# A change to a kernel

A Trainium2 kernel in raw Bass. Each change is traced through the code before it is run; then its result is given, and at the end why.

## The inputs

From the reference program:

~~~python
kernel_name = 'mk_cond_resid_d4_seqx_r8_8d15ba'
~~~

The reference program's inputs, by name, type and shape:

~~~text
x: float32 [128, 32, 128]
cond_1024: float32 [128, 128]
L0_cond_W_f: float32 [128, 128]
L0_cond_b_f: float32 [128]
L0_cond_W_i: float32 [128, 128]
L0_cond_b_i: float32 [128]
L0_cond_W_h: float32 [128, 128]
L0_cond_b_h: float32 [128]
L1_cond_W_router: float32 [8, 256]
L1_cond_router_bias: float32 [8]
L1_cond_s_w1: float32 [2, 256, 128]
L1_cond_s_w3: float32 [2, 256, 128]
L1_cond_s_w2: float32 [2, 128, 256]
L1_cond_r_w1: float32 [8, 128, 128]
L1_cond_r_w2: float32 [8, 128, 128]
L2_cond_weight: float32 [128, 128]
L3_cond_base_layer: float32 [128, 128]
L3_cond_w1: float32 [128, 128]
L3_cond_b1: float32 [128]
L3_cond_w2: float32 [128, 2048]
L3_cond_b2: float32 [2048]
L3_cond_ln_g: float32 [128]
L3_cond_ln_b: float32 [128]
~~~

## The kernel

This version passes the check below. Parts that the changes do not touch are left out, as marked.

~~~python
from contextlib import ExitStack
import concourse.bass as bass
from concourse import mybir
F32 = mybir.dt.float32
F32R = mybir.dt.float32r
BF16 = mybir.dt.bfloat16
ALU = mybir.AluOpType
ACT = mybir.ActivationFunctionType
AX_X = mybir.AxisListType.X
P = 128
B, S = 128, 32
N = B * S
NE, NS = 8, 4
RANK = 8
# ... lines 15 to 18 left out
BANK = 512
TILES = ((0, 512), (512, 1024), (1536, 1024), (2560, 1024), (3584, 512))
NT = len(TILES)
T = 1024
# ... lines 23 to 25 left out
LAG = 3
NTT = N // P
GP = B // 16
V_BF, V_BI, V_BH, V_LNG, V_LNB, V_B1, V_B2 = 0, 1, 2, 3, 4, 5, 6
V_COLS = V_B2 + 2 * RANK
AHEAD = 3
UP, SIDE, XUP, XDOWN, DOWN = 0, NS, 2 * NS, 2 * NS + NE, 2 * NS + 2 * NE
SPLIT_BLOCKS = 2 * NS + NE
SPLITS = ((), (5, 6, 7, 8, 9, 10), (4, 5, 6, 7, 8, 9, 10),
          (2, 3, 4, 5, 6, 7, 8, 9, 10), (4, 5, 6, 7, 8, 9, 10))
# ... lines 36 to 42 stand in the diff
SIGMOID_AT = (9, 9, 9, 9, 9)
INITIAL_AT, SCALING_AT, ADD_AT, WEIGH_AT, HIDDEN_AT = (
# ... lines 45 to 53 stand in the diff
            USES.append(f"gates{_t}")
        if _t > 0 or _k >= NS:
            USES.append(f"z{_t}.{_k}")
        if _k < NS:
            USES.append(f"g{_t}.{_k}")
# ... lines 59 to 65 stand in the diff
            USES.append(f"logits{_t + 1}")
        if _k == SIGMOID_AT[_t] and _t + 2 < NT:
            USES += [f"f{_t + 2}", f"i{_t + 2}"]
        if _k == SIGMOID_AT[_t] + 1 and _t + 2 < NT:
            USES.append(f"c{_t + 2}")
USES += [f"mod{NT - 1}", f"rank{NT - 1}", f"last{NT - 1}"]
PAIRS = 3
PLACE = {name: (i % PAIRS, i // PAIRS) for i, name in enumerate(USES)}
UP_BANK, SIDE_BANK = slice(0, BANK), slice(BANK, 2 * BANK)
def build(nc, xT, w0, w1, w2, w3, cond, condT, wr, vec, rbias, outT, gates_dram):
    with ExitStack() as ctx:
        def sb(name, shape, dt=F32):
            return ctx.enter_context(nc.sbuf_tensor(name, shape, dt))
        def sem(name):
            return ctx.enter_context(nc.semaphore(name))
        X = sb("X", [P, N])
# ... lines 82 to 87 left out
        h_hi = sb("h_hi", [P, LAG, T], F32R)
        h_lo = sb("h_lo", [P, LAG, T], F32R)
# ... lines 90 to 106 left out
        w3_sb = sb("w3_sb", [P, P + 2 * P * RANK])
        XA = sb("XA", [P, T])
        XBT = sb("XBT", [P, T])
        g_rows = sb("g_rows", [P, 5, T])
        cond_sb = sb("cond_sb", [P, P])
        condT_sb = sb("condT_sb", [P, B])
        wr_sb = sb("wr_sb", [P, 2 * NE])
        vec_sb = sb("vec_sb", [P, V_COLS])
# ... lines 115 to 122 left out
        quarter = sb("quarter", [P, BT, S])
        cl_sb = sb("cl_sb", [P, NTT, NE])
        st6 = sb("st6", [P, 6])
        mv = sb("mv", [P, 2])
        rs = sb("rs", [P, 2])
        aeT = sb("aeT", [P, B])
# ... lines 129 to 134 stand in the diff
        red = sb("red", [P, 6, T // P])
        blank = Cb[:, 0:BANK // 2].bitcast(BF16)
        xm, um = (post[:, i * T:(i + 1) * T] for i in range(2))
        w1_raw = post[:, 0:SPLIT_BLOCKS * P]
        XB = X[:, TILES[LATE][0]:TILES[LATE][0] + T]
        gate_rows = [g_rows[:, e, :] for e in range(5)] + [w3_sb[:, P + i * T:P + (i + 1) * T] for i in range(2)]
        ROWS = len(gate_rows)
        assert AHEAD <= ROWS
        assert B * RANK == T and SPLIT_BLOCKS * P <= 2 * T == 2 * TILES[LATE][1]
# ... lines 144 to 157 left out
        layer0 = [Layer0(t) for t in range(NT)]
# ... lines 159 to 169 left out
        pair = [ctx.enter_context(nc.psum_tensor(f"pair{i}", [P, T], F32)) for i in range(PAIRS)]
        acc = ctx.enter_context(nc.psum_tensor("acc", [P, T], F32))
        cl_ps = acc[:, 0:NE]
        d_ps = acc[:, T - B:T]
        w0_in, w2_in, w3_in, wd_in = sem("w0_in"), sem("w2_in"), sem("w3_in"), sem("wd_in")
        w1_in = [sem(f"w1_in{i}") for i in range(2)]
        x_in = [sem(f"x_in{t}") for t in range(NT)]
        cond_in, vec_in, small_in, rbias_in = sem("cond_in"), sem("vec_in"), sem("small_in"), sem("rbias_in")
        blank_ready = sem("blank_ready")
        const_step, ident_ready, tile_mask = sem("const_step"), sem("ident_ready"), sem("tile_mask")
        scan_consts, own_ready, seeded = sem("scan_consts"), sem("own_ready"), sem("seeded")
        filled = [sem(f"pair_filled{i}") for i in range(PAIRS)]
        up_filled, up_drained = sem("up_filled"), sem("up_drained")
# ... lines 183 to 188 stand in the diff
        f_normed, f_padded, info = sem("f_normed"), sem("f_padded"), sem("info")
        init_scan, x_initial, scaling = sem("init_scan"), sem("x_initial"), sem("scaling")
        weighed, hidden, x1_ready = sem("weighed"), sem("hidden"), sem("x1_ready")
        x1_hi, x1_lo = sem("x1_hi"), sem("x1_lo")
        w1_rounded, w1_split = sem("w1_rounded"), sem("w1_split")
        route_step, gates_made = sem("route_step"), sem("gates_made")
        gates_out, gated = sem("gates_out"), sem("gated")
        gates_in = [sem(f"gates_in{e}") for e in range(NE)]
        chunk_done = sem("chunk_done")
        hid_hi, hid_lo = sem("hid_hi"), sem("hid_lo")
        h_added = sem("h_added")
        x0_rounded, x0_split = sem("x0_rounded"), sem("x0_split")
        w0_rounded, w0_split, wd_rounded, wd_split = (
            sem("w0_rounded"), sem("w0_split"), sem("wd_rounded"), sem("wd_split"))
        x2_ready, xm_ready, x3_ready, um_ready = sem("x2_ready"), sem("xm_ready"), sem("x3_ready"), sem("um_ready")
        y_out = sem("y_out")
        end_x2, end_xm, end_mod, end_mul, end_x3 = (
            sem(n) for n in ("end_x2", "end_xm", "end_mod", "end_mul", "end_x3"))
        end_rank, end_um, end_last, end_y = (sem(n) for n in ("end_rank", "end_um", "end_last", "end_y"))
        END = NT - 1
        END_N = TILES[END][1]
        END_PIECES = [(h, slice(h * END_N // 2, (h + 1) * END_N // 2)) for h in range(2)]
        def at(h):
            return slice(h * BANK, h * BANK + END_N // 2)
        def tile(buf, t):
            c0, n = TILES[t]
            return buf[:, c0:c0 + n]
        def by_batch(ap):
            return ap.rearrange("p (b s) -> p b s", s=S)
        def per_batch(tab, c0, n):
            return tab[:, c0 // S:(c0 + n) // S].unsqueeze(2).to_broadcast([P, n // S, S])
# ... lines 220 to 223 left out
        def wait_filled(eng, name):
            s, n = PLACE[name]
            eng.wait_ge(filled[s], n + 1)
            return pair[s], drained[s]
        def wait_drained(eng, name):
            s, n = PLACE[name]
            eng.wait_ge(drained[s], n + 1)
        def take_pair(pe, name):
            s, n = PLACE[name]
            if n > 0:
                pe.wait_ge(drained[s], n)
            return pair[s], filled[s]
# ... lines 236 to 241 left out
                eng.wait_ge(h_added, 16 * (t - 1))
        block = ctx.enter_context(nc.Block())
        @block.sync
        def _(sp):
            sp.dma_start(w0_sb[:, :], w0).then_inc(w0_in, 16)
            sp.dma_start(condT_sb[:, :], condT).then_inc(small_in, 16)
# ... lines 248 to 258 stand in the diff
            for t in range(NT):
                c0, n = TILES[t]
                at = gates_dram[NE * c0:NE * (c0 + n)]
                wait_drained(sp, f"gates{t}")
                sp.dma_start(at.rearrange("(r c) -> r c", c=P), gates_T[0:routes[t].w, :]).then_inc(gates_out, 16)
                sp.wait_ge(gates_out, 16 * (t + 1))
                for e in range(NE):
                    row = t * NE + e
                    if e >= AHEAD:
# ... lines 268 to 275 stand in the diff
                    wait_filled(sp, "xbT")
                    sp.dma_start(tile(X, LATE), tile(xT, LATE)).then_inc(x_in[LATE], 16)
                if t > 0:
                    wait_drained(sp, f"last{t - 1}")
                    sp.dma_start(tile(outT, t - 1), tile(X, t - 1)).then_inc(y_out, 16)
            for h, c in END_PIECES:
                sp.wait_ge(end_y, h + 1)
                sp.dma_start(tile(outT, END)[:, c], tile(X, END)[:, c]).then_inc(y_out, 16)
            sp.wait_ge(y_out, 16 * (NT + 1))
        @block.gpsimd
        def _(pool):
# ... lines 287 to 300 left out
            def seed(t):
                l, b0 = layer0[t], TILES[t][0] // S
                nc.gpsimd.tensor_copy(l.seeds.rearrange("p (b s) -> p b s", s=PAD)[:, :, 0:1],
                                      condT_sb[:, b0:b0 + l.nb].unsqueeze(2)).then_inc(seeded, 1)
            nc.gpsimd.memset(layer0[0].seeds, 0.0).then_inc(scan_consts, 1)
            nc.gpsimd.memset(layer0[0].fp, 0.0).then_inc(scan_consts, 1)
# ... lines 307 to 318 left out
            seed(1)
            nc.gpsimd.memset(own[:, :, :], 1.0).then_inc(own_ready, 1)
            pool.wait_ge(own_ready, 1)
            nc.gpsimd.affine_select(out=own[:, :, :], in_=own[:, :, :], compare_op=ALU.is_ge, fill=0.0,
                                    base=0, pattern=[[-RANK, 16], [0, S]], channel_multiplier=1).then_inc(own_ready, 1)
            pool.wait_ge(own_ready, 2)
            nc.gpsimd.affine_select(out=own[:, :, :], in_=own[:, :, :], compare_op=ALU.is_ge, fill=0.0,
                                    base=RANK - 1, pattern=[[RANK, 16], [0, S]],
                                    channel_multiplier=-1).then_inc(own_ready, 1)
            def add_hidden(t):
                pool.wait_ge(x_initial, t + 1)
                pool.wait_ge(hidden, t + 1)
                pool.dma_start(tile(X, t), layer0[t].F, accum_op=ALU.add).then_inc(h_added, 16)
            pool.wait_ge(wd_rounded, 2)
            pool.dma_start(wd_lo[:, :], wd_sb[:, :], accum_op=ALU.add).then_inc(wd_split, 16)
            for t in range(1, NT):
                if t + 1 < NT:
                    pool.wait_ge(init_scan, t + 1)
                    seed(t + 1)
                    add_hidden(t + 1)
        @block.scalar
        def _(a):
            a.dma_start(tile(X, 0), tile(xT, 0)).then_inc(x_in[0], 16)
            a.dma_start(vec_sb[:, :], vec).then_inc(vec_in, 16)
# ... lines 343 to 354 stand in the diff
            def reciprocal(t):
                l = layer0[t]
                a.wait_ge(gate_sum, t + 1)
                nc.scalar.activation(l.Sum[:, 0:l.n], l.Sum[:, 0:l.n], ACT.Ln).then_inc(log_sum, 1)
                a.wait_ge(log_sum, t + 1)
                nc.scalar.activation(l.Sum[:, 0:l.n], l.Sum[:, 0:l.n], ACT.Exp, scale=-1.0).then_inc(recip_sum, 1)
            def add_eps(t):
                l = layer0[t]
                a.wait_ge(f_normed, t + 1)
                nc.scalar.activation(l.steps(l.fp), l.steps(l.fp), ACT.Identity,
                                     bias=eps_c[:, 0:1]).then_inc(f_padded, 1)
            def scores(t):
                ps, read = wait_filled(a, f"logits{t}")
                nc.scalar.activation(routes[t].flat_S, ps[:, 0:routes[t].w], ACT.Sigmoid).then_inc(read, 1)
            def store_gates(t):
                ps, read = wait_filled(a, f"gates{t}")
                if t > 0:
                    a.wait_ge(gates_out, 16 * t)
                nc.scalar.copy(gates_T[0:routes[t].w, :], ps[0:routes[t].w, 0:P]).then_inc(read, 1)
            def activate(t, k):
                n = TILES[t][1]
                if t == 0 and k < NS:
                    a.wait_ge(up_filled, k + 1)
                    ps = pair[PLACE[f"g0.{k}"][0]][:, UP_BANK]
                    nc.scalar.activation(act[:, k, 0:n], ps, ACT.Silu).then_inc(up_drained, 1)
                    return
                ps, read = wait_filled(a, f"z{t}.{k}")
# ... lines 382 to 386 left out
                nc.scalar.activation(act[:, k % 4, 0:n], ps[:, 0:n], ACT.Silu if k < NS else ACT.Gelu).then_inc(read, 1)
            def round_hidden(t, k):
# ... lines 389 to 394 left out
                if c > LAG:
                    old = SPLIT_LIST[c - 1 - LAG]
                    a.wait_ge(chunk_done, old[0] * NK + old[1] + 1)
                i = (split_count(t, k) - 1) % LAG
                nc.scalar.copy(h_hi[:, i, 0:n], act[:, k % 4, 0:n]).then_inc(hid_hi, 1)
            def round_first_input(t):
                a.wait_ge(x_in[t], 16)
                if t > 2:
                    wait_filled(a, f"c{t - 1}")
                nc.scalar.copy(x0_hi[:, 0:TILES[t][1]], tile(X, t)).then_inc(x0_rounded, 1)
            def round_input(t):
                wait_x1(a, t)
                if t >= 3:
                    wait_filled(a, f"z{t - 2}.{NK - 1}")
                nc.scalar.copy(xs_hi[t % 2][:, 0:TILES[t][1]], tile(X, t)).then_inc(x1_hi, 1)
# ... lines 410 to 422 stand in the diff
                nc.scalar.copy(tile(X, t), ps[:, 0:n]).then_inc(read, 1)
            gates(0)
            a.preload_act_table_set("natural_log_exp_and_others")
            reciprocal(0)
            a.wait_ge(ln_var, 1)
# ... lines 428 to 440 stand in the diff
                if t + 1 < NT:
                    a.preload_act_table_set("natural_log_exp_and_others")
                    reciprocal(t + 1)
                a.preload_act_table_set("silu_and_others")
                for k in range(NS):
# ... lines 446 to 471 stand in the diff
                        if k in (7, 8):
                            round_w1(k - 7)
                        if k == 10:
                            a.wait_ge(wd_in, 16)
                            nc.scalar.copy(wd_hi[:, :], wd_sb[:, :]).then_inc(wd_rounded, 1)
                            nc.scalar.mul(wd_lo[:, :], wd_sb[:, :], -1.0).then_inc(wd_rounded, 1)
# ... lines 478 to 481 left out
                    if k == SIGMOID_AT[t] and t + 1 < NT:
                        a.preload_act_table_set("sigmoid_and_others")
                        scores(t + 1)
                        if t + 2 < NT:
                            gates(t + 2)
                        a.preload_act_table_set("gelu_and_others")
            ps = pair[PLACE[f"last{END}"][0]]
            for h, c in END_PIECES:
                a.wait_ge(end_last, h + 1)
                nc.scalar.copy(tile(X, END)[:, c], ps[:, at(h)]).then_inc(end_y, 1)
        @block.vector
        def _(v):
            nc.vector.memset(blank, 0.0).then_inc(blank_ready, 1)
            v.wait_ge(ident_ready, 1)
            nc.vector.tensor_reduce(fourth[:, :], ident[:, :].rearrange("p (t q) -> p q t", q=BT), AX_X,
                                    ALU.add).then_inc(fourth_ready, 1)
# ... lines 498 to 500 left out
            def modulation():
                v.wait_ge(small_in, 16 * 2)
                v.wait_ge(w2_in, 16)
                nc.vector.tensor_scalar(ysT[:, :], condT_sb[:, :], float(P) ** -0.5, None, ALU.mult).then_inc(mod_in, 1)
                nc.vector.tensor_tensor(wsq[:, :], w2_sb[:, 0:P], w2_sb[:, 0:P], ALU.mult).then_inc(mod_in, 1)
                nc.vector.tensor_tensor(w2_sb[:, P:2 * P], w2_sb[:, P:2 * P], ident[:, :], ALU.add).then_inc(w2_ready, 1)
                v.wait_ge(mod_in, 1)
                nc.vector.tensor_tensor(ysq[:, :], ysT[:, :], ysT[:, :], ALU.mult).then_inc(mod_in, 1)
                v.wait_ge(cond_in, 16)
                nc.vector.bn_stats(st6[:, :], cond_sb[:, :]).then_inc(ln_stats, 1)
                v.wait_ge(ln_stats, 1)
                nc.vector.bn_aggr(mv[:, :], st6[:, :]).then_inc(ln_var, 1)
            def sum_gates(t):
                l = layer0[t]
                wait_drained(v, f"f{t}")
                wait_drained(v, f"i{t}")
                nc.vector.scalar_tensor_tensor(out=l.Sum[:, 0:l.n], in0=l.F, scalar=EPS, in1=l.G[:, 0:l.n],
                                               op0=ALU.add, op1=ALU.add).then_inc(gate_sum, 1)
            def candidate(t):
                l = layer0[t]
                ps, read = wait_filled(v, f"c{t}")
                wait_drained(v, f"i{t}")
# ... lines 523 to 532 stand in the diff
                l = layer0[t]
                v.wait_ge(f_padded, t + 1)
                v.wait_ge(seeded, t + 1)
                v.wait_ge(info, t + 1)
                nc.vector.tensor_tensor_scan(l.Sum, l.fp, l.seeds, 0.0, ALU.mult, ALU.add).then_inc(init_scan, 1)
            def scan_scaling(t):
                l = layer0[t]
                nc.vector.tensor_tensor_scan(l.G[:, ::-1], l.fp[:, ::-1], l.ones[:, ::-1], 1.0, ALU.mult,
                                             ALU.add).then_inc(scaling, 1)
            def add_initial(t):
                l = layer0[t]
                v.wait_ge(init_scan, t + 1)
                nc.vector.tensor_tensor(by_batch(tile(X, t)), by_batch(tile(X, t)), l.steps(l.Sum),
                                        ALU.add).then_inc(x_initial, 1)
            def weigh(t):
                l = layer0[t]
                v.wait_ge(scaling, t + 1)
                nc.vector.tensor_tensor(by_batch(l.C), by_batch(l.C), l.steps(l.G), ALU.mult).then_inc(weighed, 1)
            def accumulate(t):
                l = layer0[t]
                v.wait_ge(weighed, t + 1)
                nc.vector.tensor_tensor_scan(l.F, l.mask, l.C, 0.0, ALU.mult, ALU.add).then_inc(hidden, 1)
            def first_residual(t):
                l = layer0[t]
                v.wait_ge(hidden, t + 1)
                v.wait_ge(x_initial, t + 1)
                nc.vector.tensor_tensor(tile(X, t), tile(X, t), l.F, ALU.add).then_inc(x1_ready, 1)
            def split_input(t):
                n = TILES[t][1]
                v.wait_ge(x1_hi, t)
                nc.vector.tensor_tensor(xs_lo[t % 2][:, 0:n], tile(X, t), xs_hi[t % 2][:, 0:n].bitcast(F32),
                                        ALU.subtract).then_inc(x1_lo, 1)
            def split_w1(i):
                v.wait_ge(w1_rounded, i + 1)
                c = w1_third(i)
                nc.vector.tensor_tensor(w1_lo[:, c], w1_raw[:, c], w1_hi[:, c].bitcast(F32),
                                        ALU.subtract).then_inc(w1_split, 1)
# ... lines 570 to 580 left out
            def best(r, one_hot, m, f):
                link(nc.vector.tensor_reduce(m, r.SEL, AX_X, ALU.max))
                link(nc.vector.tensor_tensor(one_hot, r.SEL, over_e(r, m), ALU.is_equal))
                link(nc.vector.tensor_tensor(one_hot, one_hot, each_t(r, rank_e[:, :]), ALU.mult))
                link(nc.vector.tensor_reduce(f, one_hot, AX_X, ALU.max))
                link(nc.vector.tensor_tensor(one_hot, one_hot, over_e(r, f), ALU.is_equal))
            def route_first(t):
                r = routes[t]
                wait_drained(v, f"logits{t}")
                link(nc.vector.tensor_tensor(r.SEL, r.S, each_t(r, rb_sb[:, :]), ALU.add))
                best(r, r.OH1, r.red[:, 0, :], r.red[:, 1, :])
            def route_second(t):
                r = routes[t]
                link(nc.vector.scalar_tensor_tensor(out=r.SEL, in0=r.OH1, scalar=-BIG, in1=r.SEL,
                                                    op0=ALU.mult, op1=ALU.add))
                best(r, r.OH2, r.red[:, 2, :], r.red[:, 3, :])
            def route_gates(t):
                r = routes[t]
                total, share, half = r.red[:, 4, :], r.red[:, 5, :], r.red[:, 0, :]
                link(nc.vector.tensor_tensor(r.OH1, r.OH1, r.OH2, ALU.add))
                link(nc.vector.tensor_tensor(r.TMP, r.S, r.OH1, ALU.mult))
                link(nc.vector.tensor_reduce(total, r.TMP, AX_X, ALU.add))
                beside(nc.vector.tensor_scalar(half, total, GATE_EPS, 0.5, ALU.is_le, ALU.mult))
                link(nc.vector.tensor_scalar(share, total, GATE_EPS, None, ALU.add))
                link(nc.vector.reciprocal(share, share))
                link(nc.vector.scalar_tensor_tensor(out=share, in0=total, scalar=GATE_EPS, in1=share,
                                                    op0=ALU.is_gt, op1=ALU.mult))
                beside(nc.vector.tensor_tensor(r.TMP, r.TMP, over_e(r, share), ALU.mult))
                link(nc.vector.tensor_tensor(r.OH1, r.OH1, over_e(r, half), ALU.mult))
                if t > 0:
                    wait_filled(v, f"gates{t - 1}")
                nc.vector.tensor_tensor(r.out, r.TMP, r.OH1, ALU.add).then_inc(gates_made, 1)
            def multiply(t, k):
                n = TILES[t][1]
                if t == 0 and k < NS:
                    v.wait_ge(up_drained, k + 1)
                    ps, read = wait_filled(v, f"g0.{k}")
                    nc.vector.scalar_tensor_tensor(out=act[:, k, 0:n], in0=ps[:, SIDE_BANK], scalar=0.5,
                                                   in1=act[:, k, 0:n], op0=ALU.mult, op1=ALU.mult).then_inc(read, 1)
# ... lines 620 to 622 left out
                if k >= NS:
                    e = k - NS
                    v.wait_ge(gates_in[e], 16 * (t + 1))
                    nc.vector.tensor_tensor(h, h, gate_rows[(t * NE + e) % ROWS][:, 0:n], ALU.mult).then_inc(gated, 1)
                    return
                ps, read = wait_filled(v, f"g{t}.{k}")
                nc.vector.scalar_tensor_tensor(out=h, in0=ps[:, 0:n], scalar=0.5, in1=h, op0=ALU.mult,
                                               op1=ALU.mult).then_inc(read, 1)
            def split_hidden(t, k):
                n = TILES[t][1]
                c = split_count(t, k)
                i = (c - 1) % LAG
                v.wait_ge(hid_hi, c)
                nc.vector.tensor_tensor(h_lo[:, i, 0:n], act[:, k % 4, 0:n], h_hi[:, i, 0:n].bitcast(F32),
                                        ALU.subtract).then_inc(hid_lo, 1)
            def split_first_input(t):
                n = TILES[t][1]
                v.wait_ge(x0_rounded, t - 1)
                nc.vector.tensor_tensor(x0_lo[:, 0:n], tile(X, t), x0_hi[:, 0:n].bitcast(F32),
                                        ALU.subtract).then_inc(x0_split, 1)
            def second_residual(t):
                c0, n = TILES[t]
# ... lines 645 to 647 left out
                nc.vector.scalar_tensor_tensor(out=tile(X, t), in0=acc[:, 0:n], scalar=0.25, in1=tile(X, t),
                                               op0=ALU.mult, op1=ALU.add).then_inc(x2_ready, 1)
            def modulate(t):
                c0, n = TILES[t]
                v.wait_ge(x2_ready, t + 1)
                nc.vector.tensor_tensor(by_batch(xm[:, 0:n]), by_batch(tile(X, t)), per_batch(ysT, c0, n),
                                        ALU.mult).then_inc(xm_ready, 1)
            def third_residual(t):
                c0, n = TILES[t]
                if t == 0:
                    v.wait_ge(d_ready, 1)
                ps, read = wait_filled(v, f"mod{t}")
                nc.vector.tensor_tensor(by_batch(xm[:, 0:n]), by_batch(ps[:, 0:n]), per_batch(dT, c0, n),
                                        ALU.mult).then_inc(read, 1)
                wait_drained(v, f"mod{t}")
                nc.vector.tensor_tensor(tile(X, t), tile(X, t), xm[:, 0:n], ALU.add).then_inc(x3_ready, 1)
            def mask_rank(t):
# ... lines 665 to 669 left out
                ps, read = wait_filled(v, f"rank{t}")
                nc.vector.tensor_tensor(um[:, 0:n].rearrange("p (g n) -> p g n", n=BANK),
                                        ps[:, 0:n].rearrange("p (g n) -> p g n", n=BANK),
                                        own[:, :, :].rearrange("p b s -> p (b s)").unsqueeze(1)
                                        .to_broadcast([P, n // BANK, BANK]), ALU.mult).then_inc(read, 1)
            modulation()
            sum_gates(0)
            candidate(0)
            v.wait_ge(tile_mask, 3)
            v.wait_ge(cl_full, 1)
            nc.vector.tensor_tensor(cl_sb[:, :, :], cl_ps.unsqueeze(1).to_broadcast([P, NTT, NE]),
                                    of_tile[:, :].unsqueeze(2).to_broadcast([P, NTT, NE]),
# ... lines 682 to 705 stand in the diff
                    normalise(t + 1)
                for k in range(NK):
                    if t > 0 and k == MOD_AT[t] + 1:
                        third_residual(t - 1)
                    if t > 0 and k == RANK_AT[t] + 1:
                        mask_rank(t - 1)
# ... lines 712 to 714 left out
                    if t == 0 and k == 2:
                        v.wait_ge(w0_rounded, 1)
                        nc.vector.tensor_tensor(w0_lo[:, :], w0_sb[:, :], w0_hi[:, :].bitcast(F32),
                                                ALU.subtract).then_inc(w0_split, 1)
                    if t > 0:
                        if k == 0:
                            second_residual(t - 1)
                        if k == 1:
                            modulate(t - 1)
# ... lines 724 to 730 stand in the diff
                        if k == SCALING_AT[t]:
                            scan_scaling(t + 1)
                        if k == ADD_AT[t]:
                            add_initial(t + 1)
                        if k == WEIGH_AT[t]:
                            weigh(t + 1)
# ... lines 737 to 755 left out
            c0, n = TILES[END]
            for h, c in END_PIECES:
                p0, pn = c0 + c.start, c.stop - c.start
                v.wait_ge(chunk_done, NT * NK)
                wait_filled(v, f"last{END - 1}")
                nc.vector.scalar_tensor_tensor(out=tile(X, END)[:, c], in0=acc[:, c], scalar=0.25, in1=tile(X, END)[:, c],
                                               op0=ALU.mult, op1=ALU.add).then_inc(end_x2, 1)
                v.wait_ge(end_x2, h + 1)
                nc.vector.tensor_tensor(by_batch(xm[:, c]), by_batch(tile(X, END)[:, c]), per_batch(ysT, p0, pn),
                                        ALU.mult).then_inc(end_xm, 1)
            ps = pair[PLACE[f"mod{END}"][0]]
            for h, c in END_PIECES:
                p0, pn = c0 + c.start, c.stop - c.start
                v.wait_ge(end_mod, h + 1)
                nc.vector.tensor_tensor(by_batch(xm[:, c]), by_batch(ps[:, at(h)]), per_batch(dT, p0, pn),
                                        ALU.mult).then_inc(end_mul, 1)
                v.wait_ge(end_mul, h + 1)
                nc.vector.tensor_tensor(tile(X, END)[:, c], tile(X, END)[:, c], xm[:, c], ALU.add).then_inc(end_x3, 1)
            ps = pair[PLACE[f"rank{END}"][0]]
            for h, c in END_PIECES:
                v.wait_ge(end_rank, h + 1)
                nc.vector.tensor_tensor(um[:, c], ps[:, at(h)], own[:, :, :].rearrange("p b s -> p (b s)")[:, c],
                                        ALU.mult).then_inc(end_um, 1)
        @block.tensor
        def _(pe):
            def pieces(n):
                return [slice(i, i + BANK) for i in range(0, n, BANK)]
            def split_product(ps, w_hi, w_lo, x_hi, x_lo, n, first=True, last=True, before_lo=None):
                for w, x in ((w_hi, x_hi), (w_lo, x_hi), (w_hi, x_lo)):
                    if x is x_lo and before_lo is not None:
                        before_lo()
                    for c in pieces(n):
                        mm = nc.tensor.matmul(ps[:, c], w, x[:, c], start=first and w is w_hi and x is x_hi,
                                              stop=last and x is x_lo)
# ... lines 790 to 794 left out
            def project(t, m):
                ps, full = take_pair(pe, f"{'fic'[m]}{t}")
                pe.wait_ge(x_in[t], 16)
                c = slice(m * P, (m + 1) * P)
                if t < 2:
                    whole_product(ps, w0_sb[:, c], tile(X, t), TILES[t][1]).then_inc(full, 1)
                else:
                    pe.wait_ge(w0_split, 1)
                    pe.wait_ge(x0_split, t - 1)
                    split_product(ps, w0_hi[:, c], w0_lo[:, c], x0_hi, x0_lo, TILES[t][1]).then_inc(full, 1)
            def logits(t):
                r = routes[t]
                t0 = TILES[t][0] // P
                ps, full = take_pair(pe, f"logits{t}")
# ... lines 809 to 811 left out
                for i in range(r.nt):
                    mm = nc.tensor.matmul(ps[:, i * NE:(i + 1) * NE], X[:, (t0 + i) * P:(t0 + i + 1) * P],
                                          wr_sb[:, 0:NE], start=False, stop=(i == r.nt - 1))
                mm.then_inc(full, 1)
            def raw_of(i):
                return w1_raw[:, i * P:(i + 1) * P]
            def fill(t, k):
                n = TILES[t][1]
                up, side = (UP + k if k < NS else XUP + k - NS), SIDE + k
                if t == 0 and k < NS:
                    ps, full = take_pair(pe, f"g0.{k}")
                    if k == 0:
                        pe.wait_ge(w1_in[0], 16)
                    whole_product(ps[:, UP_BANK], raw_of(up), tile(X, 0), n).then_inc(up_filled, 1)
                    whole_product(ps[:, SIDE_BANK], raw_of(side), tile(X, 0), n).then_inc(full, 1)
                    return
                ps, full = take_pair(pe, f"z{t}.{k}")
                if t == 0:
                    if k == NS:
                        pe.wait_ge(w1_in[1], 16)
                    whole_product(ps, raw_of(up), tile(X, 0), n).then_inc(full, 1)
                else:
# ... lines 834 to 838 left out
                    split_product(ps, *w1_of(up), xs_hi[t % 2], xs_lo[t % 2], n,
                                  before_lo=(lambda: pe.wait_ge(x1_lo, t)) if k == 0 else None).then_inc(full, 1)
                if k >= NS:
                    return
                ps, full = take_pair(pe, f"g{t}.{k}")
                split_product(ps, *w1_of(side), xs_hi[t % 2], xs_lo[t % 2], n).then_inc(full, 1)
            def collect(t, k, half=None):
# ... lines 846 to 852 left out
                if k not in SPLITS[t]:
                    mm = whole_product(acc, wd_sb[:, i * P:(i + 1) * P], act[:, k % 4, :], n, first, last)
                else:
                    count, w = split_count(t, k), slice(i * P, (i + 1) * P)
                    i = (count - 1) % LAG
# ... lines 858 to 861 left out
                    mm = split_product(acc, wd_hi[:, w], wd_lo[:, w], h_hi[:, i, :], h_lo[:, i, :], n, first, last,
                                       before_lo=lambda: pe.wait_ge(hid_lo, split_count(t, k)))
                mm.then_inc(chunk_done, 1)
            def transpose_gates(t):
                r = routes[t]
                ps, full = take_pair(pe, f"gates{t}")
                pe.wait_ge(gates_made, t + 1)
                nc.tensor.transpose(ps[0:r.w, 0:P], r.by_e, ident[:, :]).then_inc(full, 1)
            def modulated(t):
                n = TILES[t][1]
                ps, full = take_pair(pe, f"mod{t}")
                pe.wait_ge(xm_ready, t + 1)
                whole_product(ps, w2_sb[:, 0:P], xm, n).then_inc(full, 1)
            def grouped(ps, w, x, c0, n, first=True, last=True):
                for c in pieces(n):
                    g = (c0 + c.start) // BANK
                    mm = nc.tensor.matmul(ps[:, c], w[:, g * P:(g + 1) * P], x[:, c], start=first, stop=last)
                return mm
            def rank_products(t):
# ... lines 881 to 887 stand in the diff
                c0, n = TILES[t]
                ps, full = take_pair(pe, f"last{t}")
                if t == 0:
                    pe.wait_ge(w2_ready, 1)
                    wait_drained(pe, "xbT")
# ... lines 893 to 900 stand in the diff
                mm.then_inc(full, 1)
            def keep_warm(count):
                for i in range(count):
                    nc.tensor.matmul(acc[:, NE:BANK], blank[:, 0:P], blank[:, NE:BANK], start=True, stop=True)
            pe.wait_ge(blank_ready, 1)
            for i in range(WARM):
                nc.tensor.matmul(acc[:, 0:BANK], blank[:, 0:P], blank[:, :], start=True, stop=True)
# ... lines 908 to 913 left out
            nc.tensor.matmul(d_ps, wsq[:, :], ysq[:, :], start=True, stop=True).then_inc(d_full, 1)
            for m in range(2):
                project(1, m)
            pe.wait_ge(cl_spread, 2)
            keep_warm(WARM_AE)
            pe.wait_ge(ln_out, 1)
# ... lines 920 to 928 stand in the diff
                        transpose_gates(t)
                    fill(t, k)
                    if t == 0 and k == C1_AT:
                        project(1, 2)
                    if k == 0:
                        if t > 0:
# ... lines 935 to 957 stand in the diff
                            for g in range(GP):
                                mm = nc.tensor.transpose(ps[:, g * P:(g + 1) * P], XB[:, g * P:(g + 1) * P], ident[:, :])
                            mm.then_inc(full, 1)
                    else:
                        if k == MOD_AT[t]:
                            modulated(t - 1)
# ... lines 964 to 975 left out
            c0, n = TILES[END]
            for k in range(NK - LAG, NK):
                collect(END, k)
            g = slice(c0 // BANK * P, (c0 // BANK + 1) * P)
            ps, _ = take_pair(pe, f"mod{END}")
# ... lines 981 to 983 left out
            ps, _ = take_pair(pe, f"rank{END}")
            for h, c in END_PIECES:
                pe.wait_ge(end_x3, h + 1)
                nc.tensor.matmul(ps[:, at(h)], XA[:, g], tile(X, END)[:, c], start=True, stop=True).then_inc(end_rank, 1)
            ps, _ = take_pair(pe, f"last{END}")
            for h, c in END_PIECES:
                nc.tensor.matmul(ps[:, at(h)], w2_sb[:, P:2 * P], tile(X, END)[:, c], start=True, stop=False)
                pe.wait_ge(end_um, h + 1)
                nc.tensor.matmul(ps[:, at(h)], XBT[:, g], um[:, c], start=False, stop=True).then_inc(end_last, 1)
def kernel(x, cond_1024, L0_cond_W_f, L0_cond_b_f, L0_cond_W_i, L0_cond_b_i, L0_cond_W_h, L0_cond_b_h,
# ... lines 994 to 1004 left out
    w2g = a(L3_cond_w2).reshape(P, 2, P, RANK).transpose(0, 1, 3, 2).reshape(P, 2 * P * RANK)
    b2g = a(L3_cond_b2).reshape(2, P, RANK).transpose(1, 0, 2).reshape(P, 2 * RANK)
    arrays = {
        "xT": a(x).reshape(N, P).T,
# ... lines 1009 to 1013 left out
        "w3": np.concatenate([a(L3_cond_w1), w2g], 1),
# ... lines 1015 to 1029 left out
    return np.ascontiguousarray(got.T).reshape(B, S, P)
~~~

## The check

Each version is built for the chip and then run in the instruction-level simulator with its race detector on. The run must end, and the outputs must be finite and agree with the reference within bounds. A version can fail by a data race, a semaphore race, a deadlock, NaN or inf, wrong values, a read of memory that it has not written, or a refusal by the build. The simulator fills memory that was never written with NaN and refuses most reads of bytes that still belong to an earlier tile. The race detector takes semaphore waits and drains, with what follows from them, as order. Queue order serves between TensorE's matmuls and transposes, except in the row-tile case below; on another engine it does not order a compute instruction's write after an earlier compute instruction's read, whatever the distance. It also counts as data races, when nothing orders them, two engines on one PSUM bank and 32-partition quadrant, reads included; two matmuls from different row tiles of one tiling mode into one bank and quadrant; and two Pool instructions in which different Q7 cores both read or both write the same 16 partitions, the cores being counted from each operand's start partition. A wait on an engine's compute instruction covers its earlier compute instructions. Most reads of SBUF or PSUM bytes last written under another tensor's name are refused, padding included.

## Change 1, to the kernel above

~~~diff
--- before.py
+++ after.py
@@ -36,7 +36,7 @@
 SPLIT_LIST = [(t, k) for t in range(len(TILES)) for k in SPLITS[t]]
 W1C = (3 * NS + 2 * NE) * P
 WARM = 7
-WARM_AE, WARM_X1 = 14, 5
+WARM_AE, WARM_H, WARM_XA = 5, 3, 5
 LATE = 3
 GATES_AT = (3, 2, 2, 2, 2)
 MOD_AT, RANK_AT, LAST_AT = (4, 4, 4, 4, 4), (6, 6, 6, 6, 7), (8, 8, 8, 8, 9)
@@ -45,9 +45,9 @@
     (3, 1, 1, 1, 1), (4, 2, 2, 2, 2), (5, 3, 3, 3, 3), (5, 4, 4, 4, 4), (6, 6, 6, 6, 6))
 ROUND_X0_AT, SPLIT_X0_AT = (6, 6, 6, 6, 6), (8, 8, 8, 8, 8)
 ROUND_X1_AT, SPLIT_X1_AT = (8, 8, 8, 8, 8), (9, 9, 9, 9, 9)
-H_AT, XA_AT, XB_AT, XBT_AT = 3, 5, 6, 8
+XBT_AT = 8
 C1_AT = 1
-USES = ["f0", "i0", "c0", "f1", "i1", "ae", "logits0"]
+USES = ["f0", "i0", "c0", "f1", "i1", "ae", "xb", "logits0"]
 for _t in range(NT):
     for _k in range(NK):
         if _k == GATES_AT[_t]:
@@ -59,7 +59,7 @@
         if _t == 0 and _k == C1_AT:
             USES.append("c1")
         if _t == 0:
-            USES += {H_AT: ["h"], XA_AT: ["xa"], XB_AT: ["xb"], XBT_AT: ["xbT"]}.get(_k, [])
+            USES += {XBT_AT: ["xbT"]}.get(_k, [])
         else:
             USES += {MOD_AT[_t]: [f"mod{_t - 1}"], RANK_AT[_t]: [f"rank{_t - 1}"], LAST_AT[_t]: [f"last{_t - 1}"]}.get(_k, [])
         if _k == SIGMOID_AT[_t] and _t + 1 < NT:
@@ -129,6 +129,7 @@
         hT = sb("hT", [P, B])
         ysT = sb("ysT", [P, B])
         ysq, wsq, xn = (act[:, 3, i * P:(i + 1) * P] for i in range(3))
+        h_z, h_e = (act[:, 2, i * B:(i + 1) * B] for i in range(2))
         dT = sb("dT", [P, B])
         route = sb("route", [P, 6, T // P * NE])
         gates_T = sb("gates_T", [T // P * NE, P])
@@ -183,6 +184,8 @@
         drained = [sem(f"pair_drained{i}") for i in range(PAIRS)]
         fourth_ready, cl_full, cl_spread = sem("fourth_ready"), sem("cl_full"), sem("cl_spread")
         ln_stats, ln_var, ln_log, ln_rs, ln_out = (sem(f"ln{i}") for i in range(5))
+        ae_scaled, h_full, h_biased, h_erf = (sem(n) for n in ("ae_scaled", "h_full", "h_biased", "h_erf"))
+        xa_full, xa_read = sem("xa_full"), sem("xa_read")
         mod_in, d_full, d_log, d_ready, w2_ready = (
             sem("mod_in"), sem("d_full"), sem("d_log"), sem("d_ready"), sem("w2_ready"))
         gate_sum, log_sum, recip_sum = sem("gate_sum"), sem("log_sum"), sem("recip_sum")
@@ -248,11 +251,11 @@
             sp.dma_start(wr_sb[:, :], wr).then_inc(small_in, 16)
             sp.dma_start(w2_sb[:, :], w2).then_inc(w2_in, 16)
             sp.dma_start(cond_sb[:, :], cond).then_inc(cond_in, 16)
+            sp.dma_start(tile(X, 1), tile(xT, 1)).then_inc(x_in[1], 16)
+            sp.dma_start(w3_sb[:, :], w3).then_inc(w3_in, 16)
             sp.dma_start(w1_raw[:, w1_third(0)], w1[:, w1_third(0)]).then_inc(w1_in[0], 16)
-            sp.dma_start(tile(X, 1), tile(xT, 1)).then_inc(x_in[1], 16)
             sp.dma_start(wd_sb[:, :], w1[:, XDOWN * P:W1C]).then_inc(wd_in, 16)
             sp.dma_start(w1_raw[:, w1_third(1)], w1[:, w1_third(1)]).then_inc(w1_in[1], 16)
-            sp.dma_start(w3_sb[:, :], w3).then_inc(w3_in, 16)
             for t in range(2, NT):
                 if t != LATE:
                     sp.dma_start(tile(X, t), tile(xT, t)).then_inc(x_in[t], 16)
@@ -268,8 +271,10 @@
                         sp.wait_ge(gated, row - AHEAD + 1)
                     elif t > 0:
                         sp.wait_ge(gated, t * NE)
-                    if t == 0 and 5 <= row < ROWS:
-                        wait_filled(sp, ("xa", "xb")[row - 5])
+                    if t == 0 and row == 5:
+                        sp.wait_ge(xa_full, 1)
+                    if t == 0 and row == 6:
+                        wait_filled(sp, "xb")
                     sp.dma_start(gate_rows[row % ROWS][:, 0:n], at[e * n:(e + 1) * n].partition_broadcast(P)).then_inc(
                         gates_in[e], 16)
                 if t == 0:
@@ -343,12 +348,14 @@
             a.preload_act_table_set("sigmoid_and_others")
             a.wait_ge(vec_in, 16)
             a.wait_ge(const_step, 2)
-            def gates(t):
+            def gates(t, between=None):
                 l = layer0[t]
                 if t >= 2:
                     wait_x1(a, t - 1)
                 ps, read = wait_filled(a, f"f{t}")
                 nc.scalar.activation(l.F, ps[:, 0:l.n], ACT.Sigmoid, bias=vec_sb[:, V_BF:V_BF + 1]).then_inc(read, 1)
+                if between is not None:
+                    between()
                 ps, read = wait_filled(a, f"i{t}")
                 nc.scalar.activation(l.G[:, 0:l.n], ps[:, 0:l.n], ACT.Sigmoid,
                                      bias=vec_sb[:, V_BI:V_BI + 1]).then_inc(read, 1)
@@ -410,13 +417,22 @@
             def round_w1(i):
                 a.wait_ge(w1_in[i], 16)
                 nc.scalar.copy(w1_hi[:, w1_third(i)], w1_raw[:, w1_third(i)]).then_inc(w1_rounded, 1)
-            def generated(name, dst, col):
-                ps, read = wait_filled(a, name)
+            def scale_cond():
+                ps, _ = wait_filled(a, "ae")
+                nc.scalar.activation(aeT[:, :], ps[:, 0:B], ACT.Identity, bias=vec_sb[:, V_LNB:V_LNB + 1],
+                                     scale=vec_sb[:, V_LNG:V_LNG + 1]).then_inc(ae_scaled, 1)
+            def hidden_erf():
+                a.wait_ge(h_full, 1)
+                ps = pair[PLACE["ae"][0]][:, BANK:BANK + B]
+                nc.scalar.activation(h_z, ps, ACT.Identity, bias=vec_sb[:, V_B1:V_B1 + 1]).then_inc(h_biased, 1)
+                a.wait_ge(h_biased, 1)
+                nc.scalar.activation(h_e, h_z, ACT.Erf, scale=0.5 ** 0.5).then_inc(h_erf, 1)
+            def generated(ps, dst, col):
                 for r in range(RANK):
                     done = nc.scalar.activation(dst.rearrange("p (b r) -> p r b", r=RANK)[:, r, :],
-                                                ps[:, r * B:(r + 1) * B], ACT.Identity,
+                                                ps[:, r * B:(r + 1) * B], ACT.Identity, scale=0.5,
                                                 bias=vec_sb[:, col + r:col + r + 1])
-                done.then_inc(read, 1)
+                return done
             def output(t):
                 n = TILES[t][1]
                 ps, read = wait_filled(a, f"last{t}")
@@ -428,13 +444,16 @@
             nc.scalar.activation(rs[:, 0:1], mv[:, 1:2], ACT.Ln, bias=eps_c[:, 1:2]).then_inc(ln_log, 1)
             a.wait_ge(d_full, 1)
             nc.scalar.activation(dT[:, :], d_ps, ACT.Ln, bias=eps_c[:, 0:1]).then_inc(d_log, 1)
-            add_eps(0)
             a.wait_ge(ln_log, 1)
             nc.scalar.activation(rs[:, 1:2], rs[:, 0:1], ACT.Exp, scale=-0.5).then_inc(ln_rs, 1)
             a.wait_ge(d_log, 1)
             nc.scalar.activation(dT[:, :], dT[:, :], ACT.Exp, scale=-0.5).then_inc(d_ready, 1)
+            add_eps(0)
             a.preload_act_table_set("sigmoid_and_others")
-            gates(1)
+            scale_cond()
+            gates(1, hidden_erf)
+            ps, read = wait_filled(a, "xb")
+            generated(ps, XB, V_B2 + RANK).then_inc(read, 1)
             scores(0)
             nc.scalar.copy(w0_hi[:, :], w0_sb[:, :]).then_inc(w0_rounded, 1)
             for t in range(NT):
@@ -446,26 +465,21 @@
                     if k == GATES_AT[t]:
                         store_gates(t)
                     activate(t, k)
+                    if t == 0 and k == 1:
+                        a.wait_ge(xa_full, 1)
+                        generated(acc, XA[:, :], V_B2).then_inc(xa_read, 1)
                     if k - 1 in SPLITS[t]:
                         round_hidden(t, k - 1)
                     if k == (2 if t == 0 else 1) and t + 1 < NT:
                         add_eps(t + 1)
                 a.preload_act_table_set("gelu_and_others")
                 for k in range(NS, NK):
-                    if t == 0 and k == 4:
-                        ps, read = wait_filled(a, "h")
-                        nc.scalar.activation(hT[:, :], ps[:, 0:B], ACT.Gelu,
-                                             bias=vec_sb[:, V_B1:V_B1 + 1]).then_inc(read, 1)
                     activate(t, k)
                     if k - 1 in SPLITS[t]:
                         round_hidden(t, k - 1)
                     if k == ROUND_X0_AT[t] and t + 2 < NT:
                         round_first_input(t + 2)
                     if t == 0:
-                        if k == XA_AT:
-                            generated("xa", XA[:, :], V_B2)
-                        if k == XB_AT:
-                            generated("xb", XB, V_B2 + RANK)
                         if k == XBT_AT:
                             ps, read = wait_filled(a, "xbT")
                             nc.scalar.copy(XBT[:, :], ps[:, :]).then_inc(read, 1)
@@ -523,10 +537,15 @@
                 nc.vector.scalar_tensor_tensor(out=l.C, in0=ps[:, 0:l.n], scalar=vec_sb[:, V_BH:V_BH + 1],
                                                in1=l.G[:, 0:l.n], op0=ALU.add, op1=ALU.mult).then_inc(read, 1)
             def normalise(t):
+                normalise_forget(t)
+                normalise_input(t)
+            def normalise_forget(t):
                 l = layer0[t]
                 v.wait_ge(recip_sum, t + 1)
                 nc.vector.tensor_tensor(l.steps(l.fp), by_batch(l.F), by_batch(l.Sum[:, 0:l.n]),
                                         ALU.mult).then_inc(f_normed, 1)
+            def normalise_input(t):
+                l = layer0[t]
                 wait_drained(v, f"c{t}")
                 nc.vector.tensor_tensor(l.C, l.C, l.Sum[:, 0:l.n], ALU.mult).then_inc(info, 1)
             def scan_initial(t):
@@ -682,24 +701,25 @@
                                     ALU.mult).then_inc(cl_spread, 1)
             v.wait_ge(scan_consts, 2)
             normalise(0)
+            v.wait_ge(ln_rs, 1)
+            nc.vector.tensor_scalar(xn[:, :], cond_sb[:, :], mv[:, 0:1], rs[:, 1:2], ALU.subtract,
+                                    ALU.mult).then_inc(ln_out, 1)
             scan_initial(0)
             v.wait_ge(scan_consts, 16)
             scan_scaling(0)
             add_initial(0)
+            v.wait_ge(h_erf, 1)
+            nc.vector.scalar_tensor_tensor(out=hT[:, :], in0=h_e, scalar=1.0, in1=h_z, op0=ALU.add,
+                                           op1=ALU.mult).then_inc(wait_filled(v, "ae")[1], 1)
             weigh(0)
-            v.wait_ge(ln_rs, 1)
-            nc.vector.tensor_scalar(xn[:, :], cond_sb[:, :], mv[:, 0:1], rs[:, 1:2], ALU.subtract,
-                                    ALU.mult).then_inc(ln_out, 1)
             accumulate(0)
             first_residual(0)
-            ps, read = wait_filled(v, "ae")
-            nc.vector.tensor_scalar(aeT[:, :], ps[:, 0:B], vec_sb[:, V_LNG:V_LNG + 1], vec_sb[:, V_LNB:V_LNB + 1],
-                                    ALU.mult, ALU.add).then_inc(read, 1)
             sum_gates(1)
             v.wait_ge(rbias_in, 16)
             route_first(0)
             route_second(0)
             route_gates(0)
+            normalise_forget(1)
             for t in range(NT):
                 more = t + 1 < NT
                 if t > 0 and more:
@@ -724,7 +744,7 @@
                     if t == 0:
                         if k == 1:
                             candidate(1)
-                            normalise(1)
+                            normalise_input(1)
                     if more:
                         if k == INITIAL_AT[t]:
                             scan_initial(t + 1)
@@ -881,7 +901,7 @@
                 c0, n = TILES[t]
                 ps, full = take_pair(pe, f"rank{t}")
                 if t == 0:
-                    wait_drained(pe, "xa")
+                    pe.wait_ge(xa_read, 1)
                 pe.wait_ge(x3_ready, t + 1)
                 grouped(ps, XA, tile(X, t), c0, n).then_inc(full, 1)
             def last_products(t):
@@ -893,8 +913,7 @@
                 whole_product(ps, w2_sb[:, P:2 * P], tile(X, t), n, last=False)
                 wait_drained(pe, f"rank{t}")
                 grouped(ps, XBT, um, c0, n, first=False).then_inc(full, 1)
-            def generate(i, name):
-                ps, full = take_pair(pe, name)
+            def generate(i, ps, full):
                 for r in range(RANK):
                     c = P + (i * RANK + r) * P
                     mm = nc.tensor.matmul(ps[:, r * B:(r + 1) * B], w3_sb[:, c:c + P], hT[:, :], start=True, stop=True)
@@ -920,9 +939,17 @@
             pe.wait_ge(ident_ready, 1)
             ps, full = take_pair(pe, "ae")
             nc.tensor.transpose(ps[:, 0:P], xn[:, :], ident[:, :]).then_inc(full, 1)
-            keep_warm(WARM_X1)
+            keep_warm(WARM_H)
+            pe.wait_ge(ae_scaled, 1)
+            pe.wait_ge(w3_in, 16)
+            nc.tensor.matmul(ps[:, BANK:BANK + B], w3_sb[:, 0:P], aeT[:, :], start=True, stop=True).then_inc(h_full, 1)
+            keep_warm(WARM_XA)
+            wait_drained(pe, "ae")
+            pe.wait_ge(d_ready, 1)
+            ps, full = take_pair(pe, "xb")
+            generate(1, ps, full)
+            generate(0, acc, xa_full)
             logits(0)
-            pe.wait_ge(d_ready, 1)
             for t in range(NT):
                 for k in range(NK):
                     if k == GATES_AT[t]:
@@ -935,23 +962,14 @@
                             for i in range(NK - LAG, NK):
                                 collect(t - 1, i)
                     if k >= LAG:
+                        if k == LAG and t == 0:
+                            pe.wait_ge(xa_read, 1)
                         if k == LAG and t > 0:
                             pe.wait_ge(x2_ready, t)
                         if t == 0 and k == LAG:
                             pe.wait_ge(wd_in, 16)
                         collect(t, k - LAG)
                     if t == 0:
-                        if k == H_AT:
-                            wait_drained(pe, "ae")
-                            pe.wait_ge(w3_in, 16)
-                            ps, full = take_pair(pe, "h")
-                            nc.tensor.matmul(ps[:, 0:B], w3_sb[:, 0:P], aeT[:, :], start=True,
-                                             stop=True).then_inc(full, 1)
-                        if k == XA_AT:
-                            wait_drained(pe, "h")
-                            generate(0, "xa")
-                        if k == XB_AT:
-                            generate(1, "xb")
                         if k == XBT_AT:
                             wait_drained(pe, "xb")
                             ps, full = take_pair(pe, "xbT")
~~~

### Trace

1. Hunks in order.
- Constants: `WARM_AE` 14 to 5, `WARM_X1` replaced by `WARM_H, WARM_XA`; `H_AT, XA_AT, XB_AT` go.
- `USES`: "xb" moves in front of "logits0"; "h" and "xa" leave.
- `h_z, h_e` are views of `act[:, 2, 0:256]`; six semaphores are new.
- SP: the x1 and w3 loads come earlier; row 5 waits `xa_full`, row 6 waits "xb".
- ACT: `gates` takes a callback; `scale_cond`, `hidden_erf` and a new `generated`; `add_eps(0)` later; XB and XA made early.
- Vector: `normalise` is split; `xn` earlier; an hT product replaces the aeT one; `normalise_forget(1)` precedes the loop.
- PE: h goes to bank 1 of the ae pair, XB to a pair, XA to `acc`; an `xa_read` wait at t=0, k=3.

2. Slots. `PLACE`: f0 (0,0), i0 (1,0), c0 (2,0), f1 (0,1), i1 (1,1), ae (2,1), xb (0,2), logits0 (1,2), g0.0 (2,2), g0.1 (0,3), c1 (1,3), g0.2 (2,3), gates0 (0,4), g0.3 (1,4). PE fills in that order: project 0 and 1 of tile 1, ae, xb, logits0, then the loop with c1 after `fill(0,1)`. Counts of `filled` therefore agree with the names. "h" lives inside ae's use and increments `h_full`, not `filled`, so no count shifts.

3. Does ae get exactly one drain? `scale_cond` discards the drain semaphore and increments `ae_scaled`; the Vector hT instruction increments `wait_filled(v, "ae")[1]`. Python builds the product first and the wait argument afterwards, so the `filled[2] >= 2` wait stands behind the product. That wait is harmless: `v.wait_ge(h_erf, 1)` already follows ae's fill. `drained[2]` goes c0 = 1, ae = 2, g0.0 = 3, and each later fill needs the earlier drain.

4. PSUM for ae and h. PE transposes into pair2 columns 0:128 (bank 0). ACT reads them after `filled[2] >= 2`. PE waits `ae_scaled`, then writes 512:640, which is bank 1, and ACT reads after `h_full`. PE's next write to pair2 is g0.0, gated by `drained[2] >= 2`. The Vector product that drains ae waited `h_erf`, hence it follows both ACT reads. No two engines share that pair's bank unordered.

5. Scratch in `act`. `h_z` is 128 columns, `h_e` the next 128, slot 2; `xn` is in slot 3. ACT writes `h_z`, waits `h_biased`, then writes `h_e`. Vector reads both after `h_erf`. Could `activate(0, 2)` overwrite slot 2 under the Vector read? It waits `up_filled >= 3`; PE's first such fill comes after `wait_drained(pe, "ae")`. Vector's own write in `multiply(0, 2)` waits `up_drained >= 3`, so it too follows the hT read.

6. Arithmetic. hT = (erf(z/√2) + 1)·z, twice gelu(z). Each `generated` uses `scale=0.5` with the bias added after scaling; the Trainium skill (ScalarE: Activation LUTs) gives func(scale·in + bias), so the factor two is removed and the bias is untouched. That page also lists erf in the sigmoid set, which is the one preloaded. `aeT` takes gain as scale and offset as bias, matching the removed multiply-add, and `vec_in` was waited on ACT.

7. hT to PE: `wait_drained(pe, "ae")` stands in front of both `generate` calls, and `w3_in` was waited for the h matmul. `wait_drained` needs 2, which only the hT increment can bring.

8. `acc`. Earlier users: `cl_ps` (bank 0, Vector) ends at `cl_spread >= 2`, which PE waits before `keep_warm`; `d_ps` (columns 896:1024, bank 1, ACT) ends at the dT Ln, and PE waits `d_ready` before `generate(0, acc, xa_full)`. `keep_warm` stays in columns 8:512, away from bank 1. Eight matmuls of 128 columns fill both banks, each with start and stop, so clearing bits of a neighbour hurts nothing: nothing accumulates. ACT reads after `xa_full`; PE's next printed `acc` write is `collect(0, 0)` at k=3, behind `pe.wait_ge(xa_read, 1)`. The omitted lines of `logits` are not visible, but its printed matmuls write a pair.

9. w3 overwritten? Row 5 lands in `w3_sb[:, P:P+T]`, the weights of i=0 (XA), guarded by `xa_full`; row 6 in the next T columns, i=1 (XB), guarded by "xb". PE issues XB first, and SP's row 5 wait already implies both. The first P columns are never a gate row.

10. XB and XA. XB is `X[:, 2560:3584]`. The LATE load still waits "xbT" filled, after PE's transposes, which wait `drained[0] >= 3`: f0, f1, xb. `rank_products(0)` waits `xa_read`, on the last of eight activations, which covers the earlier seven.

11. Start-up cycle? ACT: `ln_log`, dT Ln (`d_full` comes from Vector's modulation through PE), `ln_rs`, `d_ready`, then `add_eps(0)` on `f_normed >= 1`. Vector: `normalise(0)`, `ln_rs`, xn, then the scan on `f_padded`. PE: `ln_out`, ae. ACT: `scale_cond`, f1, `h_full`, erf, i1. Vector: `h_erf`, hT, and on to `sum_gates(1)`, which needs f1 and i1. PE's xb needs `drained[0] >= 2` (f1) and ae drained: neither waits on i1. XB precedes `scores(0)` on ACT and on PE alike. The chain goes forward.

12. `normalise_forget(1)` needs `recip_sum >= 2`. ACT reaches `reciprocal(1)` after `scores(0)` and the w0 copy, and needs `gate_sum >= 2`, emitted before routing. No dependence on Vector's loop. It writes tile 1's `fp`; Vector has waited `scan_consts >= 16`. `Layer0` itself is unseen; if `fp` were shared with tile 0, `f_padded` was waited and `weigh(0)` waited `scaling`, so those earlier accesses are finished. `normalise_input(1)` waits c1's drain and reads `Sum` already covered.

13. Loop at t=0: `fill(0, 1)` needs xb drained (ACT, before `scores`); c1 needs logits0; g0.2 needs `multiply(0, 0)`; gates0 needs g0.1; g0.3 needs `candidate(1)`. ACT takes XA after `activate(0, 1)`, before `activate(0, 2)`; `xa_full` is long set. PE at k=3 meets `xa_read` without a ring of waits.

14. The moved xn: `rs` is covered by `ln_rs`, and `mv` by the same wait, since ACT set it after `ln_var`. `cond_in` was waited in modulation. DMA reorder touches separate buffers with separate semaphores.

15. The riskiest new access is XA in `acc` beside `d_ps` and `collect`; `pe.wait_ge(d_ready, 1)` and `pe.wait_ge(xa_read, 1)` close it on both sides. No fault was found, only unseen aliases remain, and the forecast is that the version will pass.

Verdict before the run: it passes the check (chance of passing: 84 in 100).

### Result

The version passed the check.

## Why change 1 passed

A near version failed with a data race:

~~~text
PsumBankConflict: PSUM bank conflict (core 0): Activation READ(pair2) and the earlier DVE READ(pair2) both use PSUM bank 5, partitions 0-31, and nothing orders them: the earlier instruction is DVE instruction #21 and engine Activation is only synchronized with DVE instructions through #18.
[cut]
~~~

From that version to this one (the hunks that bear on the fault; 7 others are left out):

~~~diff
--- before.py
+++ after.py
@@ -423,9 +418,14 @@
                 a.wait_ge(w1_in[i], 16)
                 nc.scalar.copy(w1_hi[:, w1_third(i)], w1_raw[:, w1_third(i)]).then_inc(w1_rounded, 1)
+            def scale_cond():
+                ps, _ = wait_filled(a, "ae")
+                nc.scalar.activation(aeT[:, :], ps[:, 0:B], ACT.Identity, bias=vec_sb[:, V_LNB:V_LNB + 1],
+                                     scale=vec_sb[:, V_LNG:V_LNG + 1]).then_inc(ae_scaled, 1)
             def hidden_erf():
                 a.wait_ge(h_full, 1)
-                a.wait_ge(h_scaled, 1)
                 ps = pair[PLACE["ae"][0]][:, BANK:BANK + B]
-                nc.scalar.activation(h_e, ps, ACT.Erf, bias=b1_root[:, 0:1], scale=0.5 ** 0.5).then_inc(h_erf, 1)
+                nc.scalar.activation(h_z, ps, ACT.Identity, bias=vec_sb[:, V_B1:V_B1 + 1]).then_inc(h_biased, 1)
+                a.wait_ge(h_biased, 1)
+                nc.scalar.activation(h_e, h_z, ACT.Erf, scale=0.5 ** 0.5).then_inc(h_erf, 1)
             def generated(ps, dst, col):
                 for r in range(RANK):
@@ -702,16 +708,9 @@
             v.wait_ge(scan_consts, 16)
             scan_scaling(0)
-            wait_filled(v, "ae")
-            nc.vector.tensor_scalar(aeT[:, :], pair[PLACE["ae"][0]][:, 0:B], vec_sb[:, V_LNG:V_LNG + 1],
-                                    vec_sb[:, V_LNB:V_LNB + 1], ALU.mult, ALU.add).then_inc(ae_scaled, 1)
             add_initial(0)
-            weigh(0)
-            v.wait_ge(h_full, 1)
-            nc.vector.tensor_scalar(h_z, pair[PLACE["ae"][0]][:, BANK:BANK + B], vec_sb[:, V_B1:V_B1 + 1], None,
-                                    ALU.add).then_inc(h_biased, 1)
-            v.wait_ge(h_biased, 1)
             v.wait_ge(h_erf, 1)
             nc.vector.scalar_tensor_tensor(out=hT[:, :], in0=h_e, scalar=1.0, in1=h_z, op0=ALU.add,
                                            op1=ALU.mult).then_inc(wait_filled(v, "ae")[1], 1)
+            weigh(0)
             accumulate(0)
             first_residual(0)
~~~

The easiest break is the second bank of the ae pair, where h lands. In this version ACT alone reads it: `nc.scalar.activation(h_z, ps, ACT.Identity, ...)`. The Erf then takes `h_z` from SBUF after `a.wait_ge(h_biased, 1)`, and Vector forms hT from `h_e` and `h_z`, also SBUF, after `v.wait_ge(h_erf, 1)`. PE's write precedes through `h_full`, and its refill of pair2 waits for the drain that the hT instruction posts.

In the near version two engines read that bank. Vector made `h_z` from `pair[PLACE["ae"][0]][:, BANK:BANK + B]`, while ACT ran `nc.scalar.activation(h_e, ps, ACT.Erf, ...)` on the same columns. Each waited for `h_full`, but ACT did not wait for `h_biased`. The message reports two reads of pair2, bank 5, with ACT ordered only through DVE #18 and the read being #21. Tying #21 to the `h_z` instruction is likely; the message prints no operand beyond the pair.

The deciding rule is in the check's text and the message: two engines on one bank and quadrant need order, reads included. The PSUM page agrees, with ScalarE and VectorE reads measured colliding on trn2. This version on a chip is not run.

The trace in hindsight. The forecast was right. Step 4 decided it: ACT does both reads of the pair, ae's behind `filled[2] >= 2` and h's behind `h_full`, and the next PE write waits for `drained[2] >= 2`. Step 5 covers the SBUF handover. Step 15 ranks XA in `acc` as the riskiest access, whereas the near run broke on h in the pair; step 4 had already closed that place. Step 8 rested partly on left-out lines of `logits` and `collect`, and step 12 on the unprinted `Layer0`; the pass settles those doubts for the simulator's checks only.

To carry over. When work on a PSUM result is divided between ScalarE and VectorE, check that two reads of one bank and quadrant are ordered with each other, not merely each after the matmul, or that one engine reads PSUM and hands on through SBUF.
